# A change to a kernel

A Trainium2 kernel in raw Bass. Each change is traced through the code before it is run; then its result is given, and at the end why.

## The inputs

From the reference program:

~~~python
kernel_name = 'mk_gnn_ffn_d1_gnn_r8_b64d75'
~~~

The reference program's inputs, by name, type and shape:

~~~text
x: float32 [12500, 256]
src: int32 [200000]
dst: int32 [200000]
L0_gnn_W1: float32 [256, 256]
L0_gnn_b1: float32 [256]
L0_gnn_W2: float32 [256, 256]
L0_gnn_b2: float32 [256]
L0_gnn_eps: float32 []
L0_gnn_gamma: float32 [256]
L0_gnn_beta: float32 [256]
L0_ffn_gamma: float32 [256]
L0_ffn_beta: float32 [256]
L0_ffn_Wr: float32 [256, 8]
L0_ffn_br: float32 [8]
L0_ffn_W1: float32 [8, 256, 512]
L0_ffn_b1: float32 [8, 512]
L0_ffn_W2: float32 [8, 512, 256]
L0_ffn_b2: float32 [8, 256]
~~~

## The kernel

This version passes the check below. Parts that the changes do not touch are left out, as marked.

~~~python
from contextlib import ExitStack
import concourse.bass as bass
from concourse import mybir
F32, F16, I32, U32 = mybir.dt.float32, mybir.dt.float16, mybir.dt.int32, mybir.dt.uint32
ACT, ALU = mybir.ActivationFunctionType, mybir.AluOpType
AX_X = mybir.AxisListType.X
P = 128
D, KD = 256, 2
H, KH, E = 512, 4, 8
WPS = 4
STEPS = 25
WINDOWS = WPS * STEPS
ROWS = WINDOWS * P
EDGES = 200000
TILES = -(-EDGES // P)
TC = 13
TPAD = TC * P
NOWHERE = ROWS
U = 8
G = 4
TCOLS = TILES + U + 1
EPS = 1e-5
WSCALE = 64.0
CH = 10
CHUNKS = WINDOWS // CH
XB = 4
ZN = 8
RSQRT_SEED = float(0x5F3759DF)
def take(eng, sem, n=1):
    eng.wait_ge(sem, n)
    eng.sem_inc(sem, -n)
def done(eng, ins, sem):
    ins.then_inc(sem, 1)
    take(eng, sem)
# ... lines 35 to 40 left out
    for _ in range(3):
        done(dve, dve.tensor_tensor(a, y, y, ALU.mult), chain)
        done(dve, dve.tensor_tensor(a, a, hv, ALU.mult), chain)
        done(dve, dve.scalar_tensor_tensor(out=y, in0=a, scalar=1.5, in1=y, op0=ALU.add, op1=ALU.mult), chain)
def gnn_moe_kernel(nc, x, src_cols, dst_cols, dst_rows, gW1, gb1, gW2, gb2, geps, ggamma, gbeta,
                   fgamma, fbeta, fWr, fbr, fW1, fb1, fW2, fb2, out):
    table = nc.dram_tensor("normed_rows", (ROWS, 2 * D), F16, kind="Internal").ap()
    with ExitStack() as ctx:
        def sb(name, shape, dt=F32):
            return ctx.enter_context(nc.sbuf_tensor(name, shape, dt))
        def sem(name):
            return ctx.enter_context(nc.semaphore(name))
        psum = ctx.enter_context(nc.psum_tensor("psum", [P, 8, 512], F32))
# ... lines 54 to 58 left out
        nb_row = sb("nb_row", [1, 128], I32)
# ... lines 60 to 64 left out
        zeros16 = sb("zeros16", [P, 512], F16)
# ... lines 66 to 75 left out
        chain = sem("chain")
        const_in = sem("const_in")
        edges_in = sem("edges_in")
        with ExitStack() as first:
            def fsb(name, shape, dt=F32):
                return first.enter_context(nc.sbuf_tensor(name, shape, dt))
# ... lines 82 to 102 left out
            x_in = [first.enter_context(nc.semaphore(f"x_in{u}")) for u in range(XB)]
            pair_out = [first.enter_context(nc.semaphore(f"pair_out{s}")) for s in range(2)]
            x_free, stats_ready, high_ready, pair_ready = (
                first.enter_context(nc.semaphore(n)) for n in ("x_free", "stats_ready", "high_ready", "pair_ready"))
            h_free, pool_const, pool_chain = (
                first.enter_context(nc.semaphore(n)) for n in ("h_free", "pool_const", "pool_chain"))
            ends_ready, ends_turned, cols_ready, cols_turned = (
                first.enter_context(nc.semaphore(n)) for n in ("ends_ready", "ends_turned", "cols_ready", "cols_turned"))
            ident_ready = first.enter_context(nc.semaphore("ident_ready"))
            act_chain = first.enter_context(nc.semaphore("act_chain0"))
# ... lines 113 to 251 left out
            def _(pe):
                take(pe, ident_ready)
                take(pe, ends_ready)
                for n in range(2):
                    ins = pe.transpose(psum[0:WINDOWS, 0, n * P:(n + 1) * P], ends[:, n, :], ident[:])
                ins.then_inc(ends_turned, 1)
                take(pe, cols_ready)
                for n, col in enumerate((lo_k, nt_k)):
                    ins = pe.transpose(psum[0:1, 1, n * P:n * P + WINDOWS], col[0:WINDOWS, :],
                                       ident[0:WINDOWS, 0:WINDOWS])
                ins.then_inc(cols_turned, 1)
# ... lines 263 to 295 left out
        prime = sb("prime", [1, 2, 16])
        def agg(b):
            return psum[:, b, :]
        def f1(c):
            return psum[:, 2 + c % 2, :]
        def f2(tb):
            return psum[:, 4 + tb % 2, 0:D]
        mA, mB = psum[:, 6, :], psum[:, 7, :]
# ... lines 304 to 308 left out
        S = {n: sem(n) for n in names}
# ... lines 310 to 316 left out
        block = ctx.enter_context(nc.Block())
        def steps(eng, first_step, body, ffn_only):
            first_step()
            with eng.Fori(0, (STEPS - 3) // 2) as j:
                for u in range(2):
                    body(2 * j + 1 + u, u, False)
            body(STEPS - 2, 0, False)
            body(STEPS - 1, 1, True)
            ffn_only()
        @block.gpsimd
        def _(pool):
            pool.wait_ge(edges_in, 48)
            n_rounds = pool.value_load(rounds[0:1, 1:2], min_val=1, max_val=1 << 20)
# ... lines 330 to 334 left out
            with pool.Fori(0, n_rounds):
                for g in range(G):
# ... lines 337 to 346 left out
                    for j in range(U):
                        pool.indirect_dma_start(
                            ring[:, (g * U + j) * 2 * D:(g * U + j + 1) * 2 * D], None, table,
                            bass.IndirectOffsetOnAxis(ap=idx_now[:, g, j:j + 1], axis=0)).then_inc(landed[g], 16)
                    pool.reg_add(tile, tile, U)
                    pool.reg_add(left, left, -1)
        @block.sync
        def _(sp):
            n_rounds = sp.value_load(rounds[0:1, 1:2], min_val=1, max_val=1 << 20)
            with sp.Fori(0, n_rounds) as n:
                for g in range(G):
                    sp.wait_ge(landed[g], (n + 1) * (16 * U))
                    take(sp, S["onehot_ready"])
                    sp.sem_inc(S["batch_ready"], 1)
        @block.tensor
        def _(pe):
            place = pe.alloc_register("place")
            pe.reg_mov(place, 0)
            def sum_edges(k, bank):
                nb = pe.value_load(nb_row[0:1, bass.ds(k, 1)], min_val=1, max_val=1 << 20)
                pe.matmul(agg(bank), zeros16[:, 0:P], zeros16[:], start=True, stop=False)
                with pe.Fori(0, nb):
                    take(pe, S["batch_ready"])
                    at = pe.snap(place, min_val=0, max_val=(G - 1) * U * P)
                    row = pe.snap(at * (2 * D // P))
# ... lines 372 to 374 left out
                    ins.then_inc(S["batch_used"], 1)
                    pe.reg_add(place, place, U * P)
                    pe.reg_alu(place, place, G * U * P - 1, ALU.bitwise_and)
                pe.matmul(agg(bank)[:, 0:ZN], zeros16[:, 0:P], zeros16[:, 0:ZN], start=False, stop=True)\
                  .then_inc(S["agg_ready"], 1)
            def turn_z(p, bank, free):
                take(pe, S["z_ready"], 1 if p == 0 else 2)
                take(pe, free)
                for k in range(KD):
                    for i in range(2):
                        ins = pe.transpose(bank[:, k * D + i * P:k * D + (i + 1) * P],
                                           z[:, 2 * p + i, k * P:(k + 1) * P], ident[:])
                done(pe, ins, S["pe_chain"])
                pe.sem_inc(S["to_act"], 1)
                pe.sem_inc(S["z_free"], 1)
            def gnn1(p, bank, free):
                take(pe, S["zT_ready"])
                take(pe, free)
                for j in range(KD):
                    for k in range(KD):
                        ins = pe.matmul(bank[:, j * D:(j + 1) * D], gW1s[:, k, j * P:(j + 1) * P], zT[:, k, :],
                                        start=(k == 0), stop=(k == KD - 1))
                ins.then_inc(S["to_act"], 1)
            def gnn2(p, bank, free):
                take(pe, S["aT_ready"])
                take(pe, free)
                for i in range(2):
                    for k in range(KD):
                        ins = pe.matmul(bank[:, i * D:(i + 1) * D], aT[p][:, k, i * P:(i + 1) * P], gW2s[:, k, :],
                                        start=(k == 0), stop=(k == KD - 1))
                ins.then_inc(S["to_dve"], 1)
            def turn_x(p, bank, free):
                if p == 0:
                    take(pe, S["xn_ready"])
                take(pe, free)
                for k in range(KD):
                    for i in range(2):
                        ins = pe.transpose(bank[:, k * D + i * P:k * D + (i + 1) * P],
                                           r[:, 2 * p + i, k * P:(k + 1) * P], ident[:])
                ins.then_inc(S["to_act"], 1)
            def route(s):
                take(pe, S["xT_for_pe"], 2)
                take(pe, S["mA_free"])
                for i in range(WPS):
                    for k in range(KD):
                        ins = pe.matmul(mA[:, i * E:(i + 1) * E], xT32[:, k, i * P:(i + 1) * P], fWrs[:, k, :],
                                        start=(k == 0), stop=(k == KD - 1))
                ins.then_inc(S["to_dve"], 1)
            def turn_w(s):
                take(pe, S["wf_ready"])
                take(pe, S["mB_free"])
                for i in range(WPS):
                    ins = pe.transpose(mB[0:E, i * P:(i + 1) * P], wf[s][:, i, :], ident[:])
                ins.then_inc(S["to_dve"], 1)
            def out_bias(p, bank, free):
                if p == 0:
                    take(pe, S["wfT_ready"])
                take(pe, free)
                for i in range(2):
                    ins = pe.matmul(bank[:, i * D:(i + 1) * D], wfT[:, (2 * p + i) * P:(2 * p + i + 1) * P], b2s[:],
                                    start=True, stop=True)
                ins.then_inc(S["to_dve"], 1)
            def expert_in(e, c, s):
                if e == 0 and c == 0:
                    take(pe, S["xlo_ready"], 2)
                take(pe, S["f1_free"])
                n = 0
                for k in range(KD):
                    for w, v in ((w1hi, xThi), (w1lo, xThi), (w1hi, xTlo)):
                        ins = pe.matmul(f1(c), w[:, e, k, c * P:(c + 1) * P], v[s][:, k, :],
                                        start=(n == 0), stop=(n == 3 * KD - 1))
                        n += 1
                ins.then_inc(S["f1_ready"], 1)
            def expert_out(e, tb):
                if tb == 0:
                    take(pe, S["lo_ready"], KH)
                    pe.sem_inc(S["g_free"], KH)
                take(pe, S["f2_free"])
                cols = slice(tb * P, (tb + 1) * P)
                n = 0
# ... lines 455 to 460 left out
            def first_step():
                take(pe, S["opeps_ready"])
                pe.sem_inc(S["mA_free"], 1)
                pe.sem_inc(S["mB_free"], 1)
                sum_edges(0, 0)
                sum_edges(1, 1)
                take(pe, S["z_ready"])
                sum_edges(2, 0)
                turn_z(0, mA, S["mA_free"])
                gnn1(0, mA, S["mA_free"])
                gnn2(0, mA, S["mA_free"])
                sum_edges(3, 1)
# ... lines 473 to 476 left out
                sum_edges(5, 1)
                turn_x(0, mA, S["mA_free"])
                turn_x(1, mB, S["mB_free"])
            def body(b, s, last):
                for e in range(E + 1):
                    for c in range(KH):
                        if e < E:
                            expert_in(e, c, s)
                        if e > 0:
                            expert_out(e - 1, c)
                        if (e, c) == (0, 0):
                            route(s)
                        if (e, c) == (0, 1):
                            take(pe, S["z_ready"])
                            sum_edges(4 * b + 2, 0)
                        if (e, c) == (0, 2):
                            turn_w(s)
                        if (e, c) == (0, 3):
                            out_bias(0, mA, S["mA_free"])
                            out_bias(1, mB, S["mB_free"])
                        if (e, c) == (1, 0):
                            turn_z(0, mA, S["mA_free"])
                        if (e, c) == (1, 1):
                            gnn1(0, mA, S["mA_free"])
                        if (e, c) == (1, 2):
                            sum_edges(4 * b + 3, 1)
                        if (e, c) == (1, 3):
                            gnn2(0, mA, S["mA_free"])
                        if (e, c) == (2, 0):
                            turn_z(1, mB, S["mB_free"])
                        if (e, c) == (2, 1):
                            gnn1(1, mB, S["mB_free"])
                        if (e, c) == (2, 3):
                            gnn2(1, mB, S["mB_free"])
                        if (e, c) == (4, 0) and not last:
                            sum_edges(4 * b + 4, 0)
                        if (e, c) == (6, 0) and not last:
                            sum_edges(4 * b + 5, 1)
                        if (e, c) == (7, 0):
                            turn_x(0, mA, S["mA_free"])
                        if (e, c) == (7, 1):
                            turn_x(1, mB, S["mB_free"])
            def ffn_only():
                s = (STEPS - 1) % 2
                for e in range(E + 1):
                    for c in range(KH):
                        if e < E:
                            expert_in(e, c, s)
                        if e > 0:
                            expert_out(e - 1, c)
                        if (e, c) == (0, 0):
                            route(s)
                        if (e, c) == (0, 2):
                            turn_w(s)
                        if (e, c) == (0, 3):
                            out_bias(0, mA, S["mA_free"])
                            out_bias(1, mB, S["mB_free"])
            steps(pe, first_step, body, ffn_only)
        @block.scalar
        def _(act):
            w_pieces = [(fW1[e].rearrange("(k p) h -> p k h", p=P), KD) for e in range(E)] + \
                       [(fW2[e].rearrange("(k p) d -> p k d", p=P), KH) for e in range(E)]
            def load_x(b, s):
                act.dma_start(xw[s][:], x_step[STEPS - 1 - b]).then_inc(x_dma[s], 16)
            def norm_x(b, s, p):
                if p == 0:
                    take(act, x_dma[s], 16)
                take(act, S["hw_free"])
                for i in (2 * p, 2 * p + 1):
                    a = bass.ds(STEPS - 1 - b, 1)
                    ins = act.activation(hw[:, i, :], xw[s][:, i, :], ACT.Identity, bias=shift_step[:, i, a],
                                         scale=rstd_step[:, i, a])
                ins.then_inc(S["h_ready"], 1)
            def copy_zT(bank, free):
                take(act, S["to_act"])
                done(act, act.activation(zT[:].rearrange("p k n -> p (k n)"), bank, ACT.Identity), S["act_chain"])
                act.sem_inc(free, 1)
                act.sem_inc(S["zT_ready"], 1)
            def relu_a(p, bank, free):
                take(act, S["to_act"])
                for j in range(KD):
                    ins = act.activation(aT[p][:, j, :], bank[:, j * D:(j + 1) * D], ACT.Relu, bias=gb1s[:, j:j + 1])
                done(act, ins, S["act_chain"])
                act.sem_inc(free, 1)
                act.sem_inc(S["aT_ready"], 1)
            def copy_xT(p, s, bank, free):
                take(act, S["to_act"])
                cols = slice(2 * p * P, 2 * (p + 1) * P)
                for k in range(KD):
                    for dst in (xT32[:, k, cols], xThi[s][:, k, cols]):
                        ins = act.activation(dst, bank[:, k * D:(k + 1) * D], ACT.Identity, bias=fbs[:, k:k + 1],
                                             scale=fgs[:, k:k + 1])
                done(act, ins, S["act_chain"])
                act.sem_inc(free, 1)
                act.sem_inc(S["xT_for_dve"], 1)
                act.sem_inc(S["xT_for_pe"], 1)
            def apply(dst, v, ready):
                take(act, S["dev_ready"])
                for i in range(WPS):
                    ins = act.activation(dst[:, i, :], v[:, i, :], ACT.Identity, bias=small[:, 4, i:i + 1],
                                         scale=small[:, 3, i:i + 1])
                ins.then_inc(ready, 1)
            def gate_tanh():
                take(act, S["gap_ready"])
                act.activation(tanh[:], gap[:], ACT.Tanh, scale=0.5).then_inc(S["tanh_ready"], 1)
            def gelu(e, c):
                if c == 0:
                    take(act, S["hid_free"])
                take(act, S["f1_ready"])
                take(act, S["g_free"])
                for dst in (g32[:, c, :], hid_hi[e % 2][:, c, :]):
                    ins = act.activation(dst, f1(c), ACT.Gelu, bias=fb1s[:, e * KH + c:e * KH + c + 1],
                                         scale=1.0 / WSCALE)
                done(act, ins, S["act_chain"])
                act.sem_inc(S["f1_free"], 1)
                act.sem_inc(S["g_ready"], 1)
            def store_y(b, s):
                take(act, S["y_done"])
                act.dma_start(out_step[STEPS - 1 - b], y[s][:]).then_inc(out_dma[s], 16)
            def y_is_free(s):
                take(act, out_dma[s], 16)
                act.sem_inc(S["y_free"], 1)
# ... lines 599 to 616 left out
                act.sem_inc(S["g_free"], 4)
# ... lines 618 to 630 left out
                dst = (w1hi if n < E else w2hi)[:, n % E, :, :].rearrange("p k h -> p (k h)")
                take(act, w_dma[n % 2], 16)
                act.activation(dst, stage, ACT.Copy, scale=WSCALE).then_inc(S["w_hi"], 1)
            def body(b, s, last):
                for e in range(E + 1):
                    for c in range(KH):
                        if e < E:
                            gelu(e, c)
                        if (e, c) == (0, 0):
                            if not last:
                                take(act, S["x_free"])
                                load_x(b + 1, s)
                            norm_x(b, 1 - s, 1)
                        if (e, c) == (0, 1):
                            gate_tanh()
                        if (e, c) == (1, 0):
                            copy_zT(mA, S["mA_free"])
                        if (e, c) == (1, 1):
                            relu_a(0, mA, S["mA_free"])
                        if (e, c) == (2, 0):
                            copy_zT(mB, S["mB_free"])
                        if (e, c) == (2, 1):
                            relu_a(1, mB, S["mB_free"])
                        if (e, c) == (2, 3):
                            y_is_free(1 - s)
                        if (e, c) == (3, 1) and not last:
                            norm_x(b + 1, s, 0)
                        if (e, c) == (4, 0):
                            apply(t, r, S["applied"])
                        if (e, c) == (5, 3):
                            apply(t, y[1 - s], S["applied"])
                        if (e, c) == (6, 3):
                            apply(r, t, S["xn_ready"])
                        if (e, c) == (7, 1):
                            copy_xT(0, 1 - s, mA, S["mA_free"])
                        if (e, c) == (7, 2):
                            copy_xT(1, 1 - s, mB, S["mB_free"])
                store_y(b - 1, s)
            def ffn_only():
                s = (STEPS - 1) % 2
                for e in range(E):
                    for c in range(KH):
                        gelu(e, c)
                        if (e, c) == (0, 1):
                            gate_tanh()
                store_y(STEPS - 1, s)
                for s in range(2):
                    act.wait_ge(out_dma[s], 16)
            steps(act, first_step, body, ffn_only)
        @block.vector
        def _(dve):
            place, tile = dve.alloc_register("place"), dve.alloc_register("tile")
            dve.reg_mov(place, 0)
            def onehots(k, half):
                dve.reg_load(tile, lo_row[0:1, bass.ds(k, 1)])
                nb = dve.value_load(nb_row[0:1, bass.ds(k, 1)], min_val=1, max_val=1 << 20)
                done(dve, dve.tensor_scalar(iota_k[:, half, :], iota16[:], base[:, bass.ds(k, 1)], None, ALU.add), chain)
                with dve.Fori(0, nb):
                    take(dve, S["onehot_free"])
                    to = dve.snap(place, min_val=0, max_val=(G - 1) * U * P)
                    at = dve.snap(tile, min_val=0, max_val=TCOLS - U)
# ... lines 692 to 695 left out
                    dve.reg_add(place, place, U * P)
                    dve.reg_alu(place, place, G * U * P - 1, ALU.bitwise_and)
                    dve.reg_add(tile, tile, U)
            def add_z(i):
                if i % 2 == 0:
                    take(dve, S["h_ready"])
                    take(dve, S["z_free"])
                take(dve, S["agg_ready"])
                done(dve, dve.scalar_tensor_tensor(out=z[:, i, :], in0=hw[:, i, :], scalar=opeps[:, 0:1],
                                                   in1=agg(i % 2)[:, 0:D], op0=ALU.mult, op1=ALU.add), chain)
                dve.tensor_tensor(z[:, i, :], z[:, i, :], agg(i % 2)[:, D:2 * D], ALU.add).then_inc(S["z_ready"], 1)
            def residual(p, bank, free):
                two = slice(2 * p, 2 * p + 2)
                done(dve, dve.tensor_tensor(r[:, two, :], hw[:, two, :], gb2s[:].unsqueeze(1).broadcast_to([P, 2, D]),
                                            ALU.add), chain)
                dve.sem_inc(S["hw_free"], 1)
                take(dve, S["to_dve"])
                done(dve, dve.tensor_tensor(r[:, two, :], r[:, two, :], bank.rearrange("p (i d) -> p i d", i=2),
                                            ALU.add), chain)
                dve.sem_inc(free, 1)
            rstd, shift = small[:, 3, 0:WPS], small[:, 4, 0:WPS]
            def moments(v):
                for i in range(WPS):
                    ins = dve.bn_stats(bstats[:, i, :], v[:, i, :])
                done(dve, ins, chain)
                for i in range(WPS):
                    ins = dve.bn_aggr(bmv[:, i, :], bstats[:, i, :])
                done(dve, ins, chain)
            def deviations():
                rsqrt(dve, chain, rstd, bmv[:, :, 1], [small[:, n, 0:WPS] for n in range(3)])
                dve.scalar_tensor_tensor(out=shift, in0=bmv[:, :, 0], scalar=-1.0, in1=rstd,
                                         op0=ALU.mult, op1=ALU.mult).then_inc(S["dev_ready"], 1)
            def over_i(a):
                return a.unsqueeze(1).broadcast_to([P, WPS, D])
            def ln_gamma():
                take(dve, S["applied"])
                done(dve, dve.tensor_tensor(t[:], t[:], over_i(ggs[:]), ALU.mult), chain)
            def ln_beta():
                done(dve, dve.tensor_tensor(t[:], t[:], over_i(gbs[:]), ALU.add), chain)
            def add_x(s):
                take(dve, S["y_free"])
                done(dve, dve.scalar_tensor_tensor(out=y[s][:], in0=t[:], scalar=0.0, in1=xw[s][:], op0=ALU.max,
                                                   op1=ALU.add), chain)
                dve.sem_inc(S["x_free"], 1)
            def second_moments():
                take(dve, S["applied"])
                moments(t)
            def split_xT(p, s):
                take(dve, S["xT_for_dve"])
                cols = slice(2 * p * P, 2 * (p + 1) * P)
                dve.tensor_tensor(xTlo[s][:, :, cols], xT32[:, :, cols], xThi[s][:, :, cols], ALU.subtract)\
                   .then_inc(S["xlo_ready"], 1)
            def top_two():
# ... lines 749 to 751 left out
                dve.sem_inc(S["mA_free"], 1)
                for i in range(WPS):
                    ins = dve.max(top[:, i, :], logit[:, i, :])
                done(dve, ins, chain)
                dve.tensor_tensor(gap[:], top[:, :, 0], top[:, :, 1], ALU.subtract).then_inc(S["gap_ready"], 1)
                for i in range(WPS):
                    ins = dve.max_index(top_i[:, i, :], top[:, i, :], logit[:, i, :])
                done(dve, ins, chain)
                done(dve, dve.tensor_copy(top_f[:], top_i[:]), chain)
            def gates(s):
                take(dve, S["tanh_ready"])
                half = 0.5 / WSCALE
# ... lines 764 to 771 left out
                dve.sem_inc(S["wf_ready"], 1)
            def copy_wfT():
                take(dve, S["to_dve"])
                done(dve, dve.tensor_copy(wfT, mB[0:E, :]), chain)
                dve.sem_inc(S["mB_free"], 1)
                dve.sem_inc(S["wfT_ready"], 1)
            def start_y(p, s, bank, free):
                take(dve, S["to_dve"])
                two = slice(2 * p, 2 * p + 2)
                done(dve, dve.tensor_tensor(y[s][:, two, :], y[s][:, two, :], bank.rearrange("p (i d) -> p i d", i=2),
                                            ALU.add), chain)
                dve.sem_inc(free, 1)
            def rest_of_gelu(e, c):
                take(dve, S["g_ready"])
                dve.tensor_tensor(hid_lo[e % 2][:, c, :], g32[:, c, :], hid_hi[e % 2][:, c, :],
                                  ALU.subtract).then_inc(S["lo_ready"], 1)
            def add_y(e, tb, s):
                take(dve, S["f2_ready"])
                if tb == WPS - 1:
                    dve.sem_inc(S["hid_free"], 1)
                ins = dve.scalar_tensor_tensor(out=y[s][:, tb, :], in0=f2(tb), scalar=wf[s][:, tb, e:e + 1],
                                               in1=y[s][:, tb, :], op0=ALU.mult, op1=ALU.add)
                if (e, tb) == (E - 1, WPS - 1):
                    done(dve, ins, chain)
                    dve.sem_inc(S["f2_free"], 1)
                    dve.sem_inc(S["y_done"], 1)
                else:
                    ins.then_inc(S["f2_free"], 1)
            def first_step():
                dve.sem_inc(S["z_free"], 2)
                dve.sem_inc(S["f2_free"], 2)
# ... lines 803 to 809 left out
                for n in range(2 * E):
# ... lines 811 to 813 left out
                    dve.scalar_tensor_tensor(out=lo[:, n % E].rearrange("p k h -> p (k h)"), in0=stage, scalar=WSCALE,
                                             in1=hi[:, n % E].rearrange("p k h -> p (k h)"), op0=ALU.mult,
                                             op1=ALU.subtract).then_inc(S["stage_free"], 1)
                onehots(2, 0)
                add_z(1)
# ... lines 819 to 835 left out
                add_z(1)
                split_xT(0, 0)
                split_xT(1, 0)
            def body(b, s, last):
                for e in range(E + 1):
                    for c in range(KH):
                        if (e, c) == (0, 0):
                            onehots(4 * b + 2, 0)
                        if e < E:
                            rest_of_gelu(e, c)
                        if e > 0:
                            add_y(e - 1, c, s)
                        if (e, c) == (0, 0):
                            top_two()
                        if (e, c) == (0, 1):
                            gates(s)
                        if (e, c) == (0, 2):
                            copy_wfT()
                        if (e, c) == (0, 3):
                            start_y(0, s, mA, S["mA_free"])
                            start_y(1, s, mB, S["mB_free"])
                        if (e, c) == (1, 0):
                            add_z(2)
                        if (e, c) == (1, 1):
                            onehots(4 * b + 3, 1)
                        if (e, c) == (1, 3):
                            add_z(3)
                        if (e, c) == (2, 0):
                            residual(0, mA, S["mA_free"])
                        if (e, c) == (3, 0):
                            residual(1, mB, S["mB_free"])
                        if (e, c) == (3, 1):
                            moments(r)
                        if (e, c) == (3, 2):
                            deviations()
                        if (e, c) == (3, 3) and not last:
                            onehots(4 * b + 4, 0)
                        if (e, c) == (4, 1):
                            ln_gamma()
                        if (e, c) == (4, 2):
                            ln_beta()
                        if (e, c) == (4, 3):
                            add_x(1 - s)
                        if (e, c) == (5, 0):
                            moments(y[1 - s])
                        if (e, c) == (5, 1):
                            deviations()
                        if (e, c) == (5, 2) and not last:
                            add_z(0)
                        if (e, c) == (5, 3) and not last:
                            onehots(4 * b + 5, 1)
                        if (e, c) == (6, 0):
                            second_moments()
                        if (e, c) == (6, 1):
                            deviations()
                        if (e, c) == (7, 0) and not last:
                            add_z(1)
                        if (e, c) == (7, 2):
                            split_xT(0, 1 - s)
                        if (e, c) == (7, 3):
                            split_xT(1, 1 - s)
            def ffn_only():
                dve.sem_inc(S["onehot_ready"], G)
                s = (STEPS - 1) % 2
                for e in range(E + 1):
                    for c in range(KH):
                        if e < E:
                            rest_of_gelu(e, c)
                        if e > 0:
                            add_y(e - 1, c, s)
                        if (e, c) == (0, 0):
                            top_two()
                        if (e, c) == (0, 1):
                            gates(s)
                        if (e, c) == (0, 2):
                            copy_wfT()
                        if (e, c) == (0, 3):
                            start_y(0, s, mA, S["mA_free"])
                            start_y(1, s, mB, S["mB_free"])
            steps(dve, first_step, body, ffn_only)
def kernel(**inputs):
    import numpy as np
# ... lines 918 to 937 left out
    args = [nc.dram_tensor("in_" + n, a.shape, mybir.dt.from_np(a.dtype), kind="ExternalInput").ap()
            for n, a in arrays.items()]
    out = nc.dram_tensor("out", (ROWS, D), F32, kind="ExternalOutput").ap()
# ... lines 941 to 944 left out
~~~

## The check

Each version is built for the chip and then run in the instruction-level simulator with its race detector on. The run must end, and the outputs must be finite and agree with the reference within bounds. A version can fail by a data race, a semaphore race, a deadlock, NaN or inf, wrong values, a read of memory that it has not written, or a refusal by the build. The simulator fills memory that was never written with NaN and refuses most reads of bytes that still belong to an earlier tile. The race detector takes semaphore waits and drains, with what follows from them, as order. Queue order serves between TensorE's matmuls and transposes, except in the row-tile case below; on another engine it does not order a compute instruction's write after an earlier compute instruction's read, whatever the distance. It also counts as data races, when nothing orders them, two engines on one PSUM bank and 32-partition quadrant, reads included; two matmuls from different row tiles of one tiling mode into one bank and quadrant; and two Pool instructions in which different Q7 cores both read or both write the same 16 partitions, the cores being counted from each operand's start partition. A wait on an engine's compute instruction covers its earlier compute instructions. Most reads of SBUF or PSUM bytes last written under another tensor's name are refused, padding included.

## Change 1, to the kernel above

~~~diff
--- before.py
+++ after.py
@@ -25,6 +25,9 @@
 CHUNKS = WINDOWS // CH
 XB = 4
 ZN = 8
+LAG = 5
+NE = E * KH
+PARTS = ((12, 2), (14, 1), (16, 1), (19, 1), (22, None))
 RSQRT_SEED = float(0x5F3759DF)
 def take(eng, sem, n=1):
     eng.wait_ge(sem, n)
@@ -317,12 +320,15 @@
         block = ctx.enter_context(nc.Block())
         def steps(eng, first_step, body, ffn_only):
             first_step()
+            body(1, 0, True, False)
             with eng.Fori(0, (STEPS - 3) // 2) as j:
                 for u in range(2):
-                    body(2 * j + 1 + u, u, False)
-            body(STEPS - 2, 0, False)
-            body(STEPS - 1, 1, True)
+                    body(2 * j + 2 + u, 1 - u, False, False)
+            body(STEPS - 1, 1, False, True)
             ffn_only()
+        def second_product(n):
+            m = (n - LAG) % NE
+            return m // KH, m % KH, n < LAG
         @block.gpsimd
         def _(pool):
             pool.wait_ge(edges_in, 48)
@@ -362,10 +368,9 @@
         def _(pe):
             place = pe.alloc_register("place")
             pe.reg_mov(place, 0)
-            def sum_edges(k, bank):
-                nb = pe.value_load(nb_row[0:1, bass.ds(k, 1)], min_val=1, max_val=1 << 20)
-                pe.matmul(agg(bank), zeros16[:, 0:P], zeros16[:], start=True, stop=False)
-                with pe.Fori(0, nb):
+            left, now = pe.alloc_register("left"), pe.alloc_register("now")
+            def sum_batches(bank, n):
+                with pe.Fori(0, n):
                     take(pe, S["batch_ready"])
                     at = pe.snap(place, min_val=0, max_val=(G - 1) * U * P)
                     row = pe.snap(at * (2 * D // P))
@@ -375,10 +380,26 @@
                     ins.then_inc(S["batch_used"], 1)
                     pe.reg_add(place, place, U * P)
                     pe.reg_alu(place, place, G * U * P - 1, ALU.bitwise_and)
-                pe.matmul(agg(bank)[:, 0:ZN], zeros16[:, 0:P], zeros16[:, 0:ZN], start=False, stop=True)\
-                  .then_inc(S["agg_ready"], 1)
+            def sum_part(bank, most, first, last):
+                if first:
+                    pe.matmul(agg(bank), zeros16[:, 0:P], zeros16[:], start=True, stop=False)
+                pe.reg_alu(now, left, 1 << 20 if most is None else most, ALU.min)
+                pe.reg_alu(left, left, now, ALU.subtract)
+                n = pe.snap(now, min_val=0, max_val=1 << 20)
+                if first:
+                    sum_batches(bank, n)
+                else:
+                    with pe.If(n > 0):
+                        sum_batches(bank, n)
+                if last:
+                    pe.matmul(agg(bank)[:, 0:ZN], zeros16[:, 0:P], zeros16[:, 0:ZN], start=False, stop=True)\
+                      .then_inc(S["agg_ready"], 1)
+            def sum_edges(k, bank):
+                pe.reg_load(left, nb_row[0:1, bass.ds(k, 1)])
+                sum_part(bank, None, True, True)
             def turn_z(p, bank, free):
-                take(pe, S["z_ready"], 1 if p == 0 else 2)
+                if p == 1:
+                    take(pe, S["z_ready"], 2)
                 take(pe, free)
                 for k in range(KD):
                     for i in range(2):
@@ -446,9 +467,6 @@
                         n += 1
                 ins.then_inc(S["f1_ready"], 1)
             def expert_out(e, tb):
-                if tb == 0:
-                    take(pe, S["lo_ready"], KH)
-                    pe.sem_inc(S["g_free"], KH)
                 take(pe, S["f2_free"])
                 cols = slice(tb * P, (tb + 1) * P)
                 n = 0
@@ -466,6 +484,7 @@
                 sum_edges(1, 1)
                 take(pe, S["z_ready"])
                 sum_edges(2, 0)
+                take(pe, S["z_ready"])
                 turn_z(0, mA, S["mA_free"])
                 gnn1(0, mA, S["mA_free"])
                 gnn2(0, mA, S["mA_free"])
@@ -477,60 +496,66 @@
                 sum_edges(5, 1)
                 turn_x(0, mA, S["mA_free"])
                 turn_x(1, mB, S["mB_free"])
-            def body(b, s, last):
-                for e in range(E + 1):
-                    for c in range(KH):
-                        if e < E:
-                            expert_in(e, c, s)
-                        if e > 0:
-                            expert_out(e - 1, c)
-                        if (e, c) == (0, 0):
-                            route(s)
-                        if (e, c) == (0, 1):
-                            take(pe, S["z_ready"])
-                            sum_edges(4 * b + 2, 0)
-                        if (e, c) == (0, 2):
-                            turn_w(s)
-                        if (e, c) == (0, 3):
-                            out_bias(0, mA, S["mA_free"])
-                            out_bias(1, mB, S["mB_free"])
-                        if (e, c) == (1, 0):
-                            turn_z(0, mA, S["mA_free"])
-                        if (e, c) == (1, 1):
-                            gnn1(0, mA, S["mA_free"])
-                        if (e, c) == (1, 2):
-                            sum_edges(4 * b + 3, 1)
-                        if (e, c) == (1, 3):
-                            gnn2(0, mA, S["mA_free"])
-                        if (e, c) == (2, 0):
-                            turn_z(1, mB, S["mB_free"])
-                        if (e, c) == (2, 1):
-                            gnn1(1, mB, S["mB_free"])
-                        if (e, c) == (2, 3):
-                            gnn2(1, mB, S["mB_free"])
-                        if (e, c) == (4, 0) and not last:
-                            sum_edges(4 * b + 4, 0)
-                        if (e, c) == (6, 0) and not last:
-                            sum_edges(4 * b + 5, 1)
-                        if (e, c) == (7, 0):
-                            turn_x(0, mA, S["mA_free"])
-                        if (e, c) == (7, 1):
-                            turn_x(1, mB, S["mB_free"])
+            def experts(n, s, first):
+                if n < NE:
+                    expert_in(n // KH, n % KH, s)
+                if n % KH < 2 and n < NE + 2 and not (first and n < KH):
+                    count = (1, KH - 1)[n % KH]
+                    take(pe, S["lo_ready"], count)
+                    pe.sem_inc(S["g_free"], count)
+                if not (first and n < LAG):
+                    e, tb, _ = second_product(n)
+                    expert_out(e, tb)
+            def body(b, s, first, last):
+                for n in range(NE):
+                    experts(n, s, first)
+                    if n == 0:
+                        route(s)
+                    if n == 1:
+                        take(pe, S["z_ready"])
+                        sum_edges(4 * b + 2, 0)
+                    if n == 4:
+                        turn_w(s)
+                    if n == 6:
+                        out_bias(0, mA, S["mA_free"])
+                        out_bias(1, mB, S["mB_free"])
+                    if n == 7:
+                        take(pe, S["z_ready"])
+                        sum_edges(4 * b + 3, 1)
+                    if n == 8:
+                        turn_z(0, mA, S["mA_free"])
+                    if n == 10:
+                        gnn1(0, mA, S["mA_free"])
+                    if n == 11:
+                        turn_z(1, mB, S["mB_free"])
+                    if n == 12:
+                        gnn2(0, mA, S["mA_free"])
+                    if n == 13:
+                        gnn1(1, mB, S["mB_free"])
+                    if n == 15:
+                        gnn2(1, mB, S["mB_free"])
+                    for i, (at, most) in enumerate(PARTS):
+                        if n == at and not last:
+                            if i == 0:
+                                pe.reg_load(left, nb_row[0:1, bass.ds(4 * b + 4, 1)])
+                            sum_part(0, most, i == 0, most is None)
+                    if n == 26 and not last:
+                        sum_edges(4 * b + 5, 1)
+                    if n == 28:
+                        turn_x(0, mA, S["mA_free"])
+                    if n == 29:
+                        turn_x(1, mB, S["mB_free"])
             def ffn_only():
                 s = (STEPS - 1) % 2
-                for e in range(E + 1):
-                    for c in range(KH):
-                        if e < E:
-                            expert_in(e, c, s)
-                        if e > 0:
-                            expert_out(e - 1, c)
-                        if (e, c) == (0, 0):
-                            route(s)
-                        if (e, c) == (0, 2):
-                            turn_w(s)
-                        if (e, c) == (0, 3):
-                            out_bias(0, mA, S["mA_free"])
-                            out_bias(1, mB, S["mB_free"])
+                for n in range(NE + LAG):
+                    experts(n, s, False)
+                    if n == 0:
+                        route(s)
+                    if n == 4:
+                        turn_w(s)
+                    if n == 6:
+                        out_bias(0, mA, S["mA_free"])
+                        out_bias(1, mB, S["mB_free"])
             steps(pe, first_step, body, ffn_only)
         @block.scalar
         def _(act):
@@ -631,48 +656,48 @@
                 dst = (w1hi if n < E else w2hi)[:, n % E, :, :].rearrange("p k h -> p (k h)")
                 take(act, w_dma[n % 2], 16)
                 act.activation(dst, stage, ACT.Copy, scale=WSCALE).then_inc(S["w_hi"], 1)
-            def body(b, s, last):
-                for e in range(E + 1):
-                    for c in range(KH):
-                        if e < E:
-                            gelu(e, c)
-                        if (e, c) == (0, 0):
-                            if not last:
-                                take(act, S["x_free"])
-                                load_x(b + 1, s)
-                            norm_x(b, 1 - s, 1)
-                        if (e, c) == (0, 1):
-                            gate_tanh()
-                        if (e, c) == (1, 0):
-                            copy_zT(mA, S["mA_free"])
-                        if (e, c) == (1, 1):
-                            relu_a(0, mA, S["mA_free"])
-                        if (e, c) == (2, 0):
-                            copy_zT(mB, S["mB_free"])
-                        if (e, c) == (2, 1):
-                            relu_a(1, mB, S["mB_free"])
-                        if (e, c) == (2, 3):
-                            y_is_free(1 - s)
-                        if (e, c) == (3, 1) and not last:
-                            norm_x(b + 1, s, 0)
-                        if (e, c) == (4, 0):
-                            apply(t, r, S["applied"])
-                        if (e, c) == (5, 3):
-                            apply(t, y[1 - s], S["applied"])
-                        if (e, c) == (6, 3):
-                            apply(r, t, S["xn_ready"])
-                        if (e, c) == (7, 1):
-                            copy_xT(0, 1 - s, mA, S["mA_free"])
-                        if (e, c) == (7, 2):
-                            copy_xT(1, 1 - s, mB, S["mB_free"])
-                store_y(b - 1, s)
+            def body(b, s, first, last):
+                for n in range(NE):
+                    gelu(n // KH, n % KH)
+                    if n == 0:
+                        if not last:
+                            take(act, S["x_free"])
+                            load_x(b + 1, s)
+                        norm_x(b, 1 - s, 1)
+                    if n == 2:
+                        gate_tanh()
+                    if n == 6 and not first:
+                        store_y(b - 2, 1 - s)
+                    if n == 8:
+                        copy_zT(mA, S["mA_free"])
+                    if n == 10:
+                        relu_a(0, mA, S["mA_free"])
+                    if n == 11:
+                        copy_zT(mB, S["mB_free"])
+                    if n == 13:
+                        relu_a(1, mB, S["mB_free"])
+                    if n == 14 and not last:
+                        norm_x(b + 1, s, 0)
+                    if n == 15:
+                        y_is_free(1 - s)
+                    if n == 17:
+                        apply(t, r, S["applied"])
+                    if n == 22:
+                        apply(t, y[1 - s], S["applied"])
+                    if n == 26:
+                        apply(r, t, S["xn_ready"])
+                    if n == 28:
+                        copy_xT(0, 1 - s, mA, S["mA_free"])
+                    if n == 29:
+                        copy_xT(1, 1 - s, mB, S["mB_free"])
             def ffn_only():
                 s = (STEPS - 1) % 2
-                for e in range(E):
-                    for c in range(KH):
-                        gelu(e, c)
-                        if (e, c) == (0, 1):
-                            gate_tanh()
+                for n in range(NE):
+                    gelu(n // KH, n % KH)
+                    if n == 2:
+                        gate_tanh()
+                    if n == 6:
+                        store_y(STEPS - 2, 1 - s)
                 store_y(STEPS - 1, s)
                 for s in range(2):
                     act.wait_ge(out_dma[s], 16)
@@ -681,11 +706,13 @@
         def _(dve):
             place, tile = dve.alloc_register("place"), dve.alloc_register("tile")
             dve.reg_mov(place, 0)
-            def onehots(k, half):
+            left, now = dve.alloc_register("left"), dve.alloc_register("now")
+            def open_window(k, half):
                 dve.reg_load(tile, lo_row[0:1, bass.ds(k, 1)])
-                nb = dve.value_load(nb_row[0:1, bass.ds(k, 1)], min_val=1, max_val=1 << 20)
+                dve.reg_load(left, nb_row[0:1, bass.ds(k, 1)])
                 done(dve, dve.tensor_scalar(iota_k[:, half, :], iota16[:], base[:, bass.ds(k, 1)], None, ALU.add), chain)
-                with dve.Fori(0, nb):
+            def onehot_batches(half, n):
+                with dve.Fori(0, n):
                     take(dve, S["onehot_free"])
                     to = dve.snap(place, min_val=0, max_val=(G - 1) * U * P)
                     at = dve.snap(tile, min_val=0, max_val=TCOLS - U)
@@ -696,6 +723,18 @@
                     dve.reg_add(place, place, U * P)
                     dve.reg_alu(place, place, G * U * P - 1, ALU.bitwise_and)
                     dve.reg_add(tile, tile, U)
+            def onehots_part(half, most, first):
+                dve.reg_alu(now, left, 1 << 20 if most is None else most, ALU.min)
+                dve.reg_alu(left, left, now, ALU.subtract)
+                n = dve.snap(now, min_val=0, max_val=1 << 20)
+                if first:
+                    onehot_batches(half, n)
+                else:
+                    with dve.If(n > 0):
+                        onehot_batches(half, n)
+            def onehots(k, half):
+                open_window(k, half)
+                onehots_part(half, None, True)
             def add_z(i):
                 if i % 2 == 0:
                     take(dve, S["h_ready"])
@@ -795,6 +834,9 @@
                     done(dve, ins, chain)
                     dve.sem_inc(S["f2_free"], 1)
                     dve.sem_inc(S["y_done"], 1)
+                elif e == 0 and tb < 2:
+                    done(dve, ins, chain)
+                    dve.sem_inc(S["f2_free"], 1)
                 else:
                     ins.then_inc(S["f2_free"], 1)
             def first_step():
@@ -836,82 +878,80 @@
                 add_z(1)
                 split_xT(0, 0)
                 split_xT(1, 0)
-            def body(b, s, last):
-                for e in range(E + 1):
-                    for c in range(KH):
-                        if (e, c) == (0, 0):
-                            onehots(4 * b + 2, 0)
-                        if e < E:
-                            rest_of_gelu(e, c)
-                        if e > 0:
-                            add_y(e - 1, c, s)
-                        if (e, c) == (0, 0):
-                            top_two()
-                        if (e, c) == (0, 1):
-                            gates(s)
-                        if (e, c) == (0, 2):
-                            copy_wfT()
-                        if (e, c) == (0, 3):
-                            start_y(0, s, mA, S["mA_free"])
-                            start_y(1, s, mB, S["mB_free"])
-                        if (e, c) == (1, 0):
-                            add_z(2)
-                        if (e, c) == (1, 1):
-                            onehots(4 * b + 3, 1)
-                        if (e, c) == (1, 3):
-                            add_z(3)
-                        if (e, c) == (2, 0):
-                            residual(0, mA, S["mA_free"])
-                        if (e, c) == (3, 0):
-                            residual(1, mB, S["mB_free"])
-                        if (e, c) == (3, 1):
-                            moments(r)
-                        if (e, c) == (3, 2):
-                            deviations()
-                        if (e, c) == (3, 3) and not last:
-                            onehots(4 * b + 4, 0)
-                        if (e, c) == (4, 1):
-                            ln_gamma()
-                        if (e, c) == (4, 2):
-                            ln_beta()
-                        if (e, c) == (4, 3):
-                            add_x(1 - s)
-                        if (e, c) == (5, 0):
-                            moments(y[1 - s])
-                        if (e, c) == (5, 1):
-                            deviations()
-                        if (e, c) == (5, 2) and not last:
+                onehots(6, 0)
+            def experts(n, s, first):
+                if not (first and n < LAG):
+                    e, tb, before = second_product(n)
+                    add_y(e, tb, 1 - s if before else s)
+                if n < NE:
+                    rest_of_gelu(n // KH, n % KH)
+            def body(b, s, first, last):
+                for n in range(NE):
+                    experts(n, s, first)
+                    if n == 0:
+                        top_two()
+                    if n == 2:
+                        gates(s)
+                    if n == 3:
+                        add_z(2)
+                    if n == 4:
+                        copy_wfT()
+                        onehots(4 * b + 3, 1)
+                    if n == 6:
+                        start_y(0, s, mA, S["mA_free"])
+                        start_y(1, s, mB, S["mB_free"])
+                    if n == 9:
+                        add_z(3)
+                    if n == 12:
+                        residual(0, mA, S["mA_free"])
+                    if n == 15:
+                        residual(1, mB, S["mB_free"])
+                        moments(r)
+                    if n == 16:
+                        deviations()
+                    if n == 18:
+                        ln_gamma()
+                        ln_beta()
+                    if n == 19:
+                        add_x(1 - s)
+                    if n == 20:
+                        moments(y[1 - s])
+                    if n == 21:
+                        deviations()
+                    if n == 24:
+                        second_moments()
+                    if n == 25:
+                        deviations()
+                    if n == 30:
+                        split_xT(0, 1 - s)
+                        split_xT(1, 1 - s)
+                    if not last:
+                        for i, (at, most) in enumerate(PARTS):
+                            if n == at - 2:
+                                if i == 0:
+                                    open_window(4 * b + 4, 0)
+                                onehots_part(0, most, i == 0)
+                        if n == 23:
                             add_z(0)
-                        if (e, c) == (5, 3) and not last:
                             onehots(4 * b + 5, 1)
-                        if (e, c) == (6, 0):
-                            second_moments()
-                        if (e, c) == (6, 1):
-                            deviations()
-                        if (e, c) == (7, 0) and not last:
+                        if n == 27:
                             add_z(1)
-                        if (e, c) == (7, 2):
-                            split_xT(0, 1 - s)
-                        if (e, c) == (7, 3):
-                            split_xT(1, 1 - s)
+                        if n == 29:
+                            onehots(4 * b + 6, 0)
             def ffn_only():
                 dve.sem_inc(S["onehot_ready"], G)
                 s = (STEPS - 1) % 2
-                for e in range(E + 1):
-                    for c in range(KH):
-                        if e < E:
-                            rest_of_gelu(e, c)
-                        if e > 0:
-                            add_y(e - 1, c, s)
-                        if (e, c) == (0, 0):
-                            top_two()
-                        if (e, c) == (0, 1):
-                            gates(s)
-                        if (e, c) == (0, 2):
-                            copy_wfT()
-                        if (e, c) == (0, 3):
-                            start_y(0, s, mA, S["mA_free"])
-                            start_y(1, s, mB, S["mB_free"])
+                for n in range(NE + LAG):
+                    experts(n, s, False)
+                    if n == 0:
+                        top_two()
+                    if n == 2:
+                        gates(s)
+                    if n == 4:
+                        copy_wfT()
+                    if n == 6:
+                        start_y(0, s, mA, S["mA_free"])
+                        start_y(1, s, mB, S["mB_free"])
             steps(dve, first_step, body, ffn_only)
 def kernel(**inputs):
     import numpy as np
~~~

### Trace

1. Hunks in order.
   - Constants `LAG = 5`, `NE = 32` and `PARTS`.
   - `steps`: a `first` flag, shifted step numbers and slots; new helper `second_product`.
   - PE: registers `left`, `now`; `sum_edges` is split into `sum_part` and `sum_batches` (agg banks 0 and 1, `batch_ready`).
   - `turn_z`, `first_step`, body: `z_ready` takes move.
   - `expert_out`: the `lo_ready`/`g_free` exchange moves into `experts`.
   - PE body: flat over n, second product lags 5 (f2 banks 4/5; mA, mB).
   - ACT: flat body; `store_y` moves to n = 6.
   - DVE: onehots split into parts (`iota_k`, registers); `add_y` gains a `done` for e = 0, tb < 2; flat body.

2. Do steps and slots agree? `body(1, 0, True, False)`, then j = 0..10 gives b = 2 with s = 1, b = 3 with s = 0, up to b = 23 with s = 0, then `body(24, 1, False, True)`. So s = (b-1)%2 always. `ffn_only` has s = 0 for step 24. Agrees.

3. Window coverage. DVE: `onehots(6, 0)` ends first_step; body b makes 4b+3, 4b+4, 4b+5, 4b+6. PE sums 4b+2, 4b+3, 4b+4, 4b+5. At b = 1 PE takes 6, 7, 8, 9, and DVE leaves 10 for b = 2. At b = 23 DVE makes 98; the last body makes only 99. Both orders are identical.

4. Parts. With nb = 3: `now = min(3, 2) = 2`, left 1; next part 1, left 0; the others give 0, skipped by `If(n > 0)`. PE computes the same split, starts bank 0 only at `first`, and closes it at `most is None`. Between n = 12 and 22 no other PE call writes agg bank 0 (n = 1 is earlier, n = 26 uses bank 1). `left` and DVE's `tile` have no other user in n = 10..20 (onehots run at 4, 23, 29). The bank's bits are kept, as the Trainium skill's PSUM page says only a first-matmul flag in the same bank clears them.

5. Bank reuse. Old body takes of `z_ready` are 1, 1, 2; new are 1 at n = 1, 1 at n = 7, 2 in `turn_z(1)` at n = 11. Bank 1 at n = 7 is opened after add_z(1) has been taken; bank 0 at n = 12 after add_z(2) and add_z(3). `turn_z(0)` at n = 8 already has both. In first_step the take moves to before the call. Closed.

6. Hidden slots. At n = 5 the second product is m = 0, needing lo(0..3): takes of 1 at n = 4 and 3 at n = 5 give four. Body 2, n = 0: m = 27 (e = 6), whose lo were taken at n = 28 and 29; n = 1 completes e = 7 before m = 28. First body skips n < 4, and ffn_only's n = 32, 33 collect the last four. At n = 4 one `g_free` admits gelu into slot 0 only, and lo(0) has read it.
   `hid_free`: gelu(8) refills hid slot 0 after add_y(m = 3), which DVE reaches at n = 8; PE reaches expert_out(3) at n = 8 after expert_in(8), which needs only gelu(6). DVE's own write of `hid_lo` follows that add_y's `f2_ready` take. At the wrap, gelu(0) needs m = 27 at n = 0; same shape. Closed.

7. Does the early add_y collide with start_y? m = 0 runs at n = 5, m = 1 at n = 6 before `start_y(0, s...)`, which rewrites y[s] tiles 0 and 1. Both are additions, so the value does not depend on the order. The write order is closed by `elif e == 0 and tb < 2: done(dve, ins, chain)`. m = 2 and 3 follow start_y's own `done`. add_y at n = 5 reads wf[s], written in gates at n = 2 (partly left out, ending in `wf_ready`). For n < 5, `1 - s if before else s` reads wf[1-s] and y[1-s]: the previous step, never the slot gates is writing.
   Successive add_y on one tile are four apart, and DVE's `f2_ready` for m+2 depends on `f2_free` of m. Closed.

8. Output. add_y(31) at n = 4 gives `y_done`; ACT stores at n = 6 `store_y(b - 2, 1 - s)`. Body 2 stores step 0 from slot 0, then `y_is_free(0)` at n = 15, before DVE's add_x(0) at n = 19. Body 1 stores nothing and takes out_dma[1]: the passing body 1 also took it before any slot 1 store could exist, so that credit is laid down in unprinted first_step lines. Body 24 stores step 22; ffn_only stores 23 from slot 1 and 24 from slot 0, with a final wait on each. Closed.

9. mA/mB order. PE: route 0, turn_w 4, out_bias 6, turn_z 8, gnn1 10, turn_z(1) 11, gnn2 12, gnn1(1) 13, gnn2(1) 15, turn_x 28/29. ACT consumes `to_act` at 8, 10, 11, 13, 28, 29; DVE consumes `to_dve` at 0, 4, 6, 6, 12, 15. Same orders. zT is rewritten at ACT n = 11 only after relu_a(0) took gnn1(0)'s completion. `hw_free` for ACT n = 14 comes from residual(0) at DVE n = 12. Closed.

10. Layer-norm waits. dev at DVE 16, apply ACT 17, ln DVE 18, dev 21, apply 22, second_moments 24, dev 25, apply 26, turn_x PE 28, copies ACT 28/29, split DVE 30. Each wait points to an equal or earlier n. `small` is rewritten at 21 and 25 after `applied` was taken; in the next body at 16 after `xT_for_dve`, which follows the last apply through PE. Closed.

11. Can onehots block DVE ahead of PE? The ring holds G = 4 batches. At DVE n = 29 it is empty of earlier windows, since add_z(1) at 27 took `agg_ready`. A window with nb <= 4 never blocks. With nb > 4, DVE would sit at n = 29 while PE needs add_y(25) and split_xT from DVE n = 30 before its n = 1: a cycle. The same holds at n = 4 (PE n = 7 needs add_y(0) of DVE n = 5) and n = 23 (PE n = 26 needs add_y(19) of DVE n = 24). The passing version could run through here: its onehots at (0,0) needed only expert_in, route's matmuls and z.
    How large is nb? 200000 edges over 100 windows is 2000 each, 15.6 tiles; near-uniform destinations span at most about 18 tiles, or 3 batches of 8. A window beyond roughly 4000 edges would be needed to hang. The input draw is not printed.

12. The divided window 4b+4 does not have this risk: at DVE n = 20 any remainder can drain at PE n = 22, which needs gelu(20), add_y(15) at DVE n = 20 and lo up to n = 19, all already issued.

13. Operands. `reg_alu` with `ALU.min` and `ALU.subtract` works on registers of the issuing engine, and `left` is loaded before each first part. No SBUF or PSUM tensor is added. Whether `pe.If` around a `Fori` builds is not shown, but it has the form of a register compare that the language offers.

14. Weighing. No unordered access was found. The riskiest new access is add_y on y[s] ahead of start_y, closed by the added `done`. The remaining doubt is the four-batch ring against a heavy window, which would deadlock; an even spread of edges stays at 3. A pass is forecast.

Verdict before the run: it passes the check (chance of passing: 76 in 100).

### Result

The version passed the check.

## Why change 1 passed

A near version deadlocked:

~~~text
DeadlockException: Deadlock detected!
simulate(): machine quiescent with 5 timeline(s) still parked — deadlock:
  The program has branches, so an instruction said to be still to come may never run.
  Core 0: PE is stuck at I-9601 (EventSemaphore, just before kernel.py:475): lo_ready (Sem156) is 0 and must be >= 1. Everything found on this core that adds to it has run; DVE I-15655 (TensorTensor, kernel.py:825) is the last in program order.
  Core 0: SP is stuck at I-15689 (EventSemaphore): barrier_Pool_Activation_PE_DVE_SP_release (Sem97) is 0 and must be >= 1. PL I-15692 (EventSemaphore) would add 4, but comes 1 instruction after I-15691, where PL is stuck.
[cut]
~~~

From that version to this one:

~~~diff
--- before.py
+++ after.py
@@ -500,5 +500,5 @@
                 if n < NE:
                     expert_in(n // KH, n % KH, s)
-                if n % KH < 2 and not (first and n < KH):
+                if n % KH < 2 and n < NE + 2 and not (first and n < KH):
                     count = (1, KH - 1)[n % KH]
                     take(pe, S["lo_ready"], count)
~~~

The easiest place to break is the drain after the last step, where `for n in range(NE + LAG)` runs PE to n = 36 while `rest_of_gelu` stops at n = 31. The rule comes from the code: what `experts` takes from `lo_ready` must equal what DVE adds.

DVE adds 32 per step, 800 over 25 steps. Each group of four is taken as 1 and then 3, starting four products later. Body 1 skips n < 4, so the 24 bodies take 24 × 32 − 4 = 764. `ffn_only` takes 32 for n = 0 to 31, plus 1 at n = 32 and 3 at n = 33. The total is 800. The guard `n < NE + 2` admits exactly those two extra trips.

The near version lacks that guard. At n = 36, `n % KH < 2` holds again, so PE asks for one more. Its message fits: PE waits for `lo_ready` at 0 to be >= 1, and everything found that adds to it has run. The last adder named is a DVE TensorTensor, likely the final `hid_lo` subtraction. The message does not print n; the count gives n = 36. SP's line shows it waiting at a barrier, which fits PE having stopped; the lines for the remaining engines are cut and not read here.

On a chip. No chip run of this version is shown, and a pass in the simulator leaves that open.

The trace in hindsight. The forecast was right. Step 6 decided it: "ffn_only's n = 32, 33 collect the last four" is the balance the guard keeps, but n = 36, the trip where the near version hangs, was not examined.

Step 4 is false in "only a first-matmul flag in the same bank clears them": the Trainium skill's PSUM page says a transpose of 1- or 2-byte elements clears them too. No transpose between n = 12 and 22 targets bank 0, so its finding stands.

Step 8 inferred the first slot 1 credit from left-out `first_step` lines, and step 11 guessed at unprinted inputs. The pass settles both for the tested run: the credit exists and no window hung the ring. A window of more than four batches at n = 4, 23 or 29 was not run. Step 13's `pe.If` around a `Fori` did build.

To carry over. When a software-pipelined loop gets a drain longer than its producer's loop, sum every take over the drain's full range, up to its last trip, against the producer's increments, and check that a modulo condition does not fire once more.
